# A change to a kernel

A Trainium2 kernel in raw Bass. Each change is traced through the code before it is run; then its result is given, and at the end why.

## The inputs

From the reference program:

~~~python
kernel_name = 'mk_perceiver_d2_seqx_r4_d91a01'
~~~

The reference program's inputs, by name, type and shape:

~~~text
x: float32 [2, 64, 256]
ctx_2048: float32 [2, 1024, 512]
L0_xattn_Wq: float32 [256, 1024]
L0_xattn_Wkv: float32 [512, 2048]
L0_xattn_null_kv: float32 [2, 64]
L0_xattn_Wout: float32 [1024, 256]
L0_xattn_ln_scale: float32 [256]
L0_xattn_ln_bias: float32 [256]
L0_attn_Wq: float32 [256, 256]
L0_attn_Wk: float32 [256, 256]
L0_attn_Wv: float32 [256, 256]
L0_attn_Wo: float32 [256, 256]
L0_attn_bo: float32 [256]
L0_attn_ln_g: float32 [256]
L0_attn_ln_b: float32 [256]
L0_attn_q_gamma: float32 [64]
L0_attn_k_gamma: float32 [64]
L0_ffn_gate_w1: float32 [256, 256]
L0_ffn_gate_b1: float32 [256]
L0_ffn_gate_w2: float32 [8, 256]
L0_ffn_gate_b2: float32 [8]
L0_ffn_W1: float32 [1024, 256]
L0_ffn_b1: float32 [1024]
L0_ffn_W2: float32 [256, 1024]
L0_ffn_b2: float32 [256]
L0_ffn_TW1: float32 [8, 1024, 256]
L0_ffn_Tb1: float32 [8, 1024]
L0_ffn_TW2: float32 [8, 256, 1024]
L0_ffn_Tb2: float32 [8, 256]
L1_xattn_w_qkv: float32 [768, 256]
L1_xattn_w_proj: float32 [256, 256]
L1_xattn_b_proj: float32 [256]
L1_attn_norm_w: float32 [256]
L1_attn_in_w: float32 [1288, 256]
L1_attn_conv_w: float32 [768, 4]
L1_attn_conv_b: float32 [768]
L1_attn_dt_bias: float32 [8]
L1_attn_A_log: float32 [8]
L1_attn_D_param: float32 [8]
L1_attn_gnorm_w: float32 [512]
L1_attn_out_w: float32 [256, 512]
L1_attn_scorer_w1: float32 [64, 256]
L1_attn_scorer_w2: float32 [1, 64]
L1_attn_summ_w: float32 [64, 256]
L1_attn_q_w: float32 [64, 256]
L1_attn_k_w: float32 [64, 64]
L1_attn_v_w: float32 [256, 64]
L1_attn_gate_w: float32 [256, 512]
L1_ffn_W1: float32 [8, 256, 1024]
L1_ffn_b1: float32 [8, 1024]
L1_ffn_W2: float32 [8, 1024, 256]
L1_ffn_b2: float32 [8, 256]
L1_ffn_Wr: float32 [256, 8]
L1_ffn_br: float32 [8]
~~~

## The kernel

This version passes the check below. Parts that the changes do not touch are left out, as marked.

~~~python
from contextlib import ExitStack
import concourse.bass as bass
import numpy as np
from concourse import mybir
ALU = mybir.AluOpType
ACT = mybir.ActivationFunctionType
F32 = mybir.dt.float32
F32R = mybir.dt.float32r
AX_X = mybir.AxisListType.X
P = 128
B, NQ, DIM = 2, 64, 256
TOK = B * NQ
NCTX, CTX = 1024, 512
KT = DIM // P
CT = CTX // P
KEYT = NCTX // P
H0, DH0 = 16, 64
INNER = H0 * DH0
PAIRS = H0 // 2
HA = 4
F, E = 1024, 8
FT = F // P
H1, DH1 = 16, 16
DIN, DST, NH, HD = 512, 128, 8, 64
CONV, TAPS = DIN + 2 * DST, 4
CHT = CONV // P
PAD = NQ + TAPS - 1
POOL, SD, RETDIM = 50, 64, 16
UNIT = 2048
UNITS = (["wq", "wk0", "wk1", "wv0", "wv1", "wout", "att", "f1b"] + [f"f1e{e}" for e in range(E)]
         + ["f2b"] + [f"f2e{e}" for e in range(E)] + ["xat", "mb1", "mb2", "mb3"]
         + [f"m1e{e}" for e in range(E)] + [f"m2e{e}" for e in range(E)])
RELEASE = {u: n + 1 for n, u in enumerate(UNITS)}
NR, NA, NB, NC = 4, 5, 4, 4
CONST = {}
COLS = {}
VECS = {}
def _lay(table, items):
    at = 0
    for name, n in items:
        table[name] = (at, at + n)
        at += n
    return at
NCONST = _lay(CONST, [("ident", P), ("ones", P), ("same", P), ("causal", P), ("tie", P), ("neg", P),
                      ("hmask", 8), ("neghalf", 1), ("dec", E), ("fold", NQ), ("headof", 2)])
NCOLS = _lay(COLS, [("gate_b1", KT), ("conv_w", CHT * TAPS), ("conv_b", CHT), ("nk", 1), ("gw2", KT * E),
                    ("wr", KT * E)])
NVECS = _lay(VECS, [("ln_scale", DIM), ("ln_bias", DIM), ("ln_g", DIM), ("ln_b", DIM), ("bo", DIM),
                    ("qk_gamma", 2 * DH0), ("gate_b2", E), ("nv", DH0), ("b_proj", DIM), ("norm_w", DIM),
                    ("gnorm_w", DIN), ("dt_bias", NH), ("A_log", NH), ("D_param", NH), ("sw2", SD), ("br", E)])
BIAS1, BIAS2 = (0, F), (F, F + DIM)
NROWS = F + DIM
N_RSQRT, RSQRT_QK = 11, 4
ROWT = B * PAIRS
GROUPS = ROWT // 2
CHUNKS, CHUNK = 16, 1024
TURN = PAIRS
SPLIT_AT = {0: (4, 5), 1: (6,), 2: (7,), TURN - 1: (8, 9), TURN: (12, 13), TURN + 1: (14,), TURN + 2: (15,)}
SPLIT_AT_Q = {(b, 2 * k + 1): n for b, first in ((0, 0), (1, 10)) for k, n in enumerate(range(first, 4 + 8 * b))}
def plan_places():
    last, plan = {}, []
    def put(unit, place, after=None):
        need = RELEASE[last[place]] if place in last else 0
        if after:
            need = max(need, RELEASE[after])
        last[place] = unit
        plan.append((unit, place, need))
# ... lines 68 to 74 left out
        put(unit, place, after="wout" if n < len(cycle) and place >= NR else None)
# ... lines 76 to 80 left out
PLAN = plan_places()
PLACE = {unit: place for unit, place, _ in PLAN}
LANDED = {unit: 16 * sum(1 for _, q, _ in PLAN[:n + 1] if q == place) for n, (unit, place, _) in enumerate(PLAN)}
def bc(ap, axis, n):
    shape = list(ap.shape)
    shape.insert(axis, n)
    return ap.unsqueeze(axis).to_broadcast(shape)
def cut(base, at, *free):
    n = 1
    for f in free:
        n *= f
    ap = base[:, at:at + n]
    if len(free) == 1:
        return ap
    axes = "abcd"[:len(free)]
    return ap.rearrange(f"p ({' '.join(axes)}) -> p {' '.join(axes)}", **dict(zip(axes, free)))
ONCE = {
    "tensor_made": [
        "null_ps", "out0_ps", "qkT_ps", "simA_ps", "ptA_ps", "pvA_ps", "outA_ps", "gh_ps", "g_ps",
        "qk1_ps", "v1_ps", "o1tok_ps", "out1_ps", "xbc_ps", "dt_ps", "z_ps", "decay_ps", "G_ps",
        "xs_ps", "ym_ps", "ygT_ps", "y_tok_ps", "sc_ps", "pq_ps", "km_ps", "vm_ps", "lg_ps",
        "scT_ps", "rank_ps", "pmT_ps", "ret_ps", "retT_ps", "gate_ps", "route_ps", "maskT_ps"],
    "scalar_made": [
        "sq_ready", "qkT_sb", "simA_exp", "ptA_sb", "gT_sb", "expA", "xbc_sbA", "dte",
        "conv_tanh", "z_tanh", "dtl", "ex_ready", "gm_ready", "ygT_sb", "pq_sb", "sct", "km_sb",
        "vm_sb", "pm_exp", "pmT_sb", "retT_sb", "gate_tanh", "rz", "maskT_sb"],
    "vector_made": [
        "null_sb", "nv_ready", "qk_ready", "simA_max", "probsA", "hm_ready", "k1_sb", "o1_ready", "xbc_sbV",
        "dtn_ready", "conv_done", "dtA_ready", "xs_act", "M_ready", "yg_ready", "scz", "scb_ready",
        "cmp_ready", "lmax", "pm_ready", "ret_sb", "mask_ready", "dm_ready", "rneg", "result"],
}
def perceiver_kernel(nc, x_in, ctx_in, ctxT_in, units_in, const_in, cols_in, vecs_in, rows_in, gate_in, out):
    with ExitStack() as stack:
        def sb(name, *free):
            return stack.enter_context(nc.sbuf_tensor(name, [P, *free], F32))
        names = {}
        def ev(name):
            if name not in names:
                names[name] = stack.enter_context(nc.semaphore(name))
            return names[name]
        ticked = {kind: [] for kind in ONCE}
        def made(name):
            kind = next(k for k, results in ONCE.items() if name in results)
            return ev(kind), ONCE[kind].index(name) + 1
        def tick(name):
            kind = next(k for k, results in ONCE.items() if name in results)
            ticked[kind].append(name)
            assert ticked[kind] == ONCE[kind][:len(ticked[kind])], "ONCE is not in the program's order"
            return ev(kind), 1
        with ExitStack() as pairs:
            def pair(name, *free):
                return [pairs.enter_context(nc.sbuf_tensor(name + half, [P, *free], F32R)) for half in ("_hi", "_lo")]
            CXT = pair("ctx_turned", CT, NCTX)
            CXN = pair("ctx_split", KEYT, CTX)
            QP = pair("q_keys", CT, PAIRS, P)
            PT = pair("probs_turned", KEYT, 2 * P)
        ctxmem = sb("ctxmem", (NB + NC) * UNIT)
        ctxT = cut(ctxmem, 0, B, KT, NCTX)
        ctxN = cut(ctxmem, B * KT * NCTX, B, KEYT, DIM)
        arena = sb("arena", 8 * UNIT)
        fixed = sb("fixed", NR * UNIT)
        pbuf = sb("pbuf", 4 * 1152)
        work = sb("work", PAIRS * TOK)
# ... lines 144 to 149 left out
        xn = sb("xn", DIM)
        xT = sb("xT", KT, TOK)
        vsb = sb("vsb", DIM)
        small = sb("small", 320)
        def c_(name):
            return const[:, CONST[name][0]:CONST[name][1]]
        def p_(name):
            return cols[:, COLS[name][0]:COLS[name][1]]
        def v_(name):
            return vecs[:, VECS[name][0]:VECS[name][1]]
        def unit(name):
            n = PLACE[name]
            if n < NR:
                return fixed[:, n * UNIT:(n + 1) * UNIT]
            if n < NR + NA:
                return arena[:, (n - NR) * UNIT:(n - NR + 1) * UNIT]
            n = (n - NR - NA + NC) % (NB + NC)
            return ctxmem[:, n * UNIT:(n + 1) * UNIT]
        ident = c_("ident")
        cw = p_("conv_w").rearrange("p (t k) -> p t k", t=CHT)
        W = [stack.enter_context(nc.psum_tensor(f"W{n}", [P, 1024], F32)) for n in range(4)]
        def bank(n):
            return W[n // 2][:, 512 * (n % 2):512 * (n % 2) + 512]
# ... lines 173 to 186 left out
        z1 = cut(small, 192, B * PAIRS, 2)
        z1s, rinv1 = cut(small, 224, B * PAIRS), cut(small, 240, B * PAIRS)
        dta, dtm, dtn, dte = (cut(small, 256 + 8 * n, NH) for n in range(4))
        dt, expA, dtA, dtAn = (cut(small, 128 + 8 * n, NH) for n in range(4))
# ... lines 191 to 200 left out
        QB = [cut(work, 0, PAIRS, P), cut(pbuf, 3072, PAIRS, P)]
        NVL = cut(vsb, 0, 2, DH0)
        DW = [cut(hn, P * n, 2, NQ) for n in range(2)]
        gatew = cut(pbuf, 4096, KT, DIM)
        scr = arena[:, NA * UNIT:]
        QK, QKT, PA = cut(scr, 0, 512), cut(scr, 512, 4, TOK), cut(scr, 1024, HA, TOK)
        SA, PTA, SQ = cut(scr, 1536, HA, NQ), cut(scr, 1792, HA, TOK), cut(scr, 2304, 512)
        XE = cut(scr, 0, E, KT, TOK)
        U, UT = cut(scr, 2048, F), cut(scr, 3072, FT, TOK)
        HG, HM, GT = cut(scr, 4096, KT, TOK), cut(scr, 4352, KT, B * E), cut(scr, 4400, TOK)
        DM, MASKT, ACC = cut(scr, 4096, E * TOK), cut(scr, 5120, TOK), cut(scr, 5248, DIM)
        QZ = cut(scr, 0, 2, B, 8, NQ)
        PT1 = [cut(scr, 2048 + 1152 * n, 9, TOK) for n in range(2)]
        SELF, O1, K1 = cut(scr, 4352, B, PAIRS, NQ), cut(scr, 5376, B, PAIRS, 2, DH1), cut(scr, 5888, 2, TOK)
        probs1 = cut(pbuf, 0, 4, 1152)
        Q1 = cut(work, 0, 2, TOK)
        XP, C1 = cut(scr, 0, CHT, B, PAD), cut(scr, 832, CHT, TOK)
        XC, TH = cut(scr, 1600, CHT, TOK), cut(scr, 2368, CHT * TOK)
        ZS, ZT, XS = cut(scr, 3136, DIN), cut(scr, 3648, DIN), cut(scr, 4160, DIN)
        DTX, Y2, GM = cut(scr, 4672, DIN), cut(scr, 5184, DIN), cut(scr, 5696, TOK)
        DX = cut(scr, 0, DIN)
        EX, MT = cut(pbuf, 0, NH, TOK), cut(pbuf, 1024, NH, TOK)
        YG, YGT = cut(pbuf, 2048, DIN), cut(pbuf, 2560, 4, TOK)
        PQ, KM, VM = cut(pbuf, 3072, 2, TOK), cut(pbuf, 3328, TOK), cut(pbuf, 3456, DIM)
        SCB, SCT, CMP, CMP2, KEEP, KEEPS = (cut(pbuf, 3712 + P * n, P) for n in range(6))
        LG, PEN, PM, PMT = (cut(work, P * n, P) for n in range(4))
        RET, RETT = cut(work, 512, DIM), cut(work, 768, KT, TOK)
# ... lines 228 to 233 left out
        def bank67(kind, n):
            return bank(6 + uses67.index((kind, n)) % 2)
        def qp_bank(b, j):
            ps = bank(j % 4) if b == 0 else bank67("ql_sb", PAIRS + j)
            return ps.rearrange("p (c m) -> p c m", c=CT)
        def chunk_of(n, part):
            k = n % 4
            return CXT[part][:, k, :] if n % 8 < 4 else CXN[part][:, 2 * k:2 * k + 2, :]
        def stage_of(n):
            return stage[n % 2] if n % 8 < 4 else stage[n % 2].rearrange("p (t c) -> p t c", t=2)
        def f32(ap):
            return ap.bitcast(F32)
# ... lines 246 to 250 left out
            def load(n):
                name, place, used = PLAN[n]
                if used:
                    sync.wait_ge(ev("units_used"), used)
                sync.dma_start(unit(name), units_in[UNITS.index(name)]).then_inc(ev(f"place{place}"), 16)
# ... lines 256 to 274 left out
            def load_chunk(n):
                b, k = n // 8, n % 4
                if n >= 2:
                    pool.wait_ge(ev("ctx_lo"), n - 1)
                if n % 8 < 4:
                    pool.dma_start(stage[n % 2], ctxT_in[b, k * P:(k + 1) * P]).then_inc(ev(f"chunk{n % 2}"), 16)
                else:
                    pool.dma_start(stage[n % 2].rearrange("p (t c) -> p t c", t=2),
                                   ctx_in[b, 2 * k * P:2 * (k + 1) * P].rearrange("(t p) c -> p t c", p=P))\
                        .then_inc(ev(f"chunk{n % 2}"), 16)
# ... lines 285 to 289 left out
                pool.tensor_tensor(dst, src, c_("neghalf").to_broadcast([P, wide]), ALU.pow)\
# ... lines 291 to 309 left out
        def _(act):
            turned = [0]
            def keep_xT(ps):
                turned[0] += 1
                act.wait_ge(ev("xT_ps"), turned[0])
                act.copy(xT[:, :, :], ps[:, 0:DIM].rearrange("p (k t) -> p k t", k=KT)).then_inc(ev("xT_sb"), 1)
            def hidden(n, func):
                for hf in range(2):
                    act.wait_ge(ev("pre_ps"), 2 * n + hf + 1)
                    act.activation(U[:, hf * 512:(hf + 1) * 512], bank(4 + hf), func).then_inc(ev("u_ready"), 1)
# ... lines 320 to 325 left out
            def keep_hi(n):
                act.wait_ge(ev(f"chunk{n % 2}"), 16 * (n // 2 + 1))
                if n == 8:
                    act.wait_ge(ev("sim_done"), TURN)
                if n == 12:
                    act.wait_ge(ev("op_ps"), CT * GROUPS // 2)
                act.copy(chunk_of(n, 0), stage_of(n)).then_inc(ev("ctx_hi"), 1)
            def keep_q_hi(b):
                if b:
                    act.wait_ge(ev("sim_done"), TURN)
                for j in range(PAIRS):
                    act.wait_ge(ev("qp_ps"), b * PAIRS + j + 1)
                    act.copy(QP[0][:, :, j, :], qp_bank(b, j)).then_inc(ev("qh_sb"), 1)
                    if (b, j) in SPLIT_AT_Q:
                        keep_hi(SPLIT_AT_Q[b, j])
            def keep_probs_hi(r):
                for c in range(2):
                    act.wait_ge(ev("pt_ps"), 2 * r + c + 1)
                    act.copy(PT[0][:, 4 * c:4 * c + 4, (r % 2) * P:(r % 2 + 1) * P],
                             bank(4 + c).rearrange("p (t m) -> p t m", t=4)).then_inc(ev("ph_sb"), 1)
            def keep_op(g):
                for c in range(CT):
                    act.wait_ge(ev("op_ps"), CT * g + c + 1)
                    if g >= 2 and c == 0:
                        act.wait_ge(ev("oT_ps"), g - 1)
                    act.copy(op[g % 2][:, c], bank67("op_sb", CT * g + c)[:, 0:2 * P].rearrange("p (h q) -> p h q", h=4))\
                        .then_inc(ev("op_sb"), 1)
            def softmax0(r):
                for n in SPLIT_AT.get(r, ()):
                    keep_hi(n)
                act.wait_ge(ev("negm_ready"), r + 1)
                if r >= 2:
                    act.wait_ge(ev("pt_ps"), 2 * (r - 1))
                act.activation(probs0[:, r % 2, :], W[r % 2][:, :], ACT.Exp, bias=negm[:, r:r + 1],
                               accum_out=stat[:, r, 1:2]).then_inc(ev("exp_done"), 1)
                act.activation(stat[:, r, 0:1], null_s[:, r:r + 1], ACT.Exp, bias=negm[:, r:r + 1])\
                    .then_inc(ev("p0_done"), 1)
                act.wait_ge(ev("rinv_ready"), r + 1)
                act.mul(probs0[:, r % 2, :], probs0[:, r % 2, :], rinv0[:, r:r + 1]).then_inc(ev("probs_ready"), 1)
# ... lines 365 to 381 left out
            act.wait_ge(ev("qkv_ps"), 1)
            act.activation(SQ, bank(2), ACT.Square).then_inc(*tick("sq_ready"))
            act.wait_ge(ev("qkv_ps"), 2)
            act.copy(vsb[:, :], bank(3)[:, 0:DIM]).then_inc(ev("v_sb"), 1)
            act.wait_ge(*made("qkT_ps"))
            act.copy(QKT, bank(4).rearrange("p (t m) -> p t m", t=4)).then_inc(*tick("qkT_sb"))
            act.wait_ge(*made("simA_max"))
            act.activation(SA, SA, ACT.Exp, scale=DH0 ** -0.5).then_inc(*tick("simA_exp"))
            act.wait_ge(*made("ptA_ps"))
            act.copy(PTA, bank(7).rearrange("p (t m) -> p t m", t=4)).then_inc(*tick("ptA_sb"))
            keep_xT(bank(1))
            keep_xT(bank(0))
# ... lines 394 to 398 left out
            act.wait_ge(ev("gT_ps"), 1)
            act.copy(GT[0:E + 1, :], bank(3)[0:E + 1, 0:TOK]).then_inc(*tick("gT_sb"))
            hidden(0, ACT.Gelu_apprx_tanh)
            keep_xT(bank(4))
            act.wait_ge(*made("v1_ps"))
            act.copy(vsb[:, :], bank(6)[:, 0:DIM]).then_inc(ev("v_sb"), 1)
            act.wait_ge(ev("self_ps"), 1)
            act.copy(SELF[:, 0], bank(4).rearrange("p (j q) -> p j q", j=PAIRS)).then_inc(ev("self_sb"), 1)
            act.wait_ge(ev("pads_zero"), 4)
            for r in range(ROWT + 2):
                if r >= 2:
                    q = r - 2
                    for n, (t, bk) in enumerate(((0, 4), (6, 7))):
                        act.wait_ge(ev("pt1_ps"), 3 * q + (1, 3)[n])
                        if q >= 2:
                            act.wait_ge(ev("pv1_ps"), q - 1)
                        act.copy(PT1[q % 2][:, t:t + 3, :], bank(bk)[:, 0:3 * P].rearrange("p (t m) -> p t m", t=3))\
                            .then_inc(ev("pt1_sbA"), 1)
                if r < ROWT:
# ... lines 418 to 420 left out
                    if r >= 4:
                        act.wait_ge(ev("pt1_ps"), 3 * (r - 3))
                    act.activation(probs1[:, r % 4, 0:NCTX], W[r % 2][:, :], ACT.Exp, bias=negm[:, m:m + 1],
                                   accum_out=z1[:, m, 0:1]).then_inc(ev("exp1_ctx"), 1)
                    act.activation(probs1[:, r % 4, NCTX + NQ * b:NCTX + NQ * (b + 1)], SELF[:, b, j, :], ACT.Exp,
                                   bias=negm[:, m:m + 1], accum_out=z1[:, m, 1:2]).then_inc(ev("exp1_done"), 1)
            keep_xT(bank(4))
            act.activation(expA, v_("A_log"), ACT.Exp).then_inc(*tick("expA"))
            keep_xT(bank(0))
            act.wait_ge(*made("xbc_ps"))
            act.copy(XP[:, 4:6, :, TAPS - 1:], bank(3)[:, 0:2 * TOK].rearrange("p (t b q) -> p t b q", t=2, b=B))\
                .then_inc(*tick("xbc_sbA"))
            act.wait_ge(*made("xbc_sbA"))
            act.wait_ge(*made("xbc_sbV"))
            for t in range(CHT):
                act.activation(C1[:, t, :].rearrange("p (b q) -> p b q", b=B), XP[:, t, :, TAPS - 1:], ACT.Identity,
                               bias=p_("conv_b")[:, t:t + 1], scale=cw[:, t, TAPS - 1:TAPS]).then_inc(ev("tap3"), 1)
            act.wait_ge(*made("dtn_ready"))
            act.activation(dte, dtn, ACT.Exp).then_inc(*tick("dte"))
            act.wait_ge(*made("conv_done"))
            act.activation(TH, C1.rearrange("p t m -> p (t m)"), ACT.Tanh, scale=0.5).then_inc(*tick("conv_tanh"))
            act.wait_ge(*made("z_ps"))
            act.activation(ZT, bank(4), ACT.Tanh, scale=0.5).then_inc(*tick("z_tanh"))
            act.wait_ge(*made("dte"))
            act.activation(dte, dte, ACT.Ln, bias=1.0).then_inc(*tick("dtl"))
            act.wait_ge(*made("decay_ps"))
            act.activation(EX, W[1][:, :].rearrange("p (h t) -> p h t", h=NH), ACT.Exp).then_inc(*tick("ex_ready"))
            act.wait_ge(*made("G_ps"))
            act.mul(GM, bank(6)[:, 0:TOK], 0.25).then_inc(*tick("gm_ready"))
            act.wait_ge(*made("ygT_ps"))
            act.copy(YGT, bank(0).rearrange("p (t m) -> p t m", t=4)).then_inc(*tick("ygT_sb"))
            keep_xT(bank(0))
            act.wait_ge(*made("pq_ps"))
            act.copy(PQ[0:SD], bank(2)[0:SD, 0:2 * TOK].rearrange("p (n t) -> p n t", n=2)).then_inc(*tick("pq_sb"))
            act.wait_ge(*made("scz"))
            act.activation(sct, scz, ACT.Tanh, scale=0.5).then_inc(*tick("sct"))
            act.wait_ge(*made("km_ps"))
            act.copy(KM[0:SD, :], bank(3)[0:SD, 0:TOK]).then_inc(*tick("km_sb"))
            act.wait_ge(*made("vm_ps"))
            act.copy(VM, bank(4)[:, 0:DIM]).then_inc(*tick("vm_sb"))
            act.wait_ge(*made("lmax"))
            act.activation(PM, LG, ACT.Exp, bias=lmax, accum_out=zsum).then_inc(*tick("pm_exp"))
            act.wait_ge(*made("pmT_ps"))
            act.copy(PMT, bank(0)[:, 0:P]).then_inc(*tick("pmT_sb"))
            act.wait_ge(*made("retT_ps"))
            act.copy(RETT, bank(3)[:, 0:DIM].rearrange("p (k t) -> p k t", k=KT)).then_inc(*tick("retT_sb"))
            act.wait_ge(*made("gate_ps"))
            act.activation(GTH, bank(6)[:, 0:DIM], ACT.Tanh, scale=0.5).then_inc(*tick("gate_tanh"))
# ... lines 469 to 479 left out
        def _(dve):
            steps, asked, given = [0], [0], [0]
            def step(ins):
                steps[0] += 1
                ins.then_inc(ev("vector_step"), 1)
                dve.wait_ge(ev("vector_step"), steps[0])
            def rsqrt(ins):
                asked[0] += 1
                ins.then_inc(ev("var_ready"), 1)
                dve.wait_ge(ev("rstd_ready"), asked[0])
            def norm(src, dst, eps):
                step(dve.bn_stats(st6, src))
                step(dve.bn_aggr(mv, st6))
                rsqrt(dve.tensor_scalar(ve, mv[:, 1:2], eps, None, ALU.add))
                return dve.tensor_scalar(dst, src, mv[:, 0:1], rstd, ALU.subtract, ALU.mult)
            def give(ins):
                given[0] += 1
                ins.then_inc(ev("xn_ready"), 1)
            def use_hidden(n):
                for hf in range(2):
                    dve.wait_ge(ev("uT_ps"), 2 * n + hf + 1)
                    dve.tensor_copy(UT[:, 4 * hf:4 * hf + 4, :], bank(6 + hf).rearrange("p (t m) -> p t m", t=4))\
                        .then_inc(ev("uT_sb"), 1)
# ... lines 503 to 512 left out
            def keep_lo(n):
                dve.wait_ge(ev("ctx_hi"), n + 1)
                dve.tensor_tensor(chunk_of(n, 1), stage_of(n), f32(chunk_of(n, 0)), ALU.subtract)\
                    .then_inc(ev("ctx_lo"), 1)
            def keep_q_lo(b):
                for j in range(PAIRS):
                    dve.wait_ge(ev("qh_sb"), b * PAIRS + j + 1)
                    dve.tensor_tensor(QP[1][:, :, j, :], qp_bank(b, j), f32(QP[0][:, :, j, :]), ALU.subtract)\
                        .then_inc(ev("ql_sb"), 1)
                    if (b, j) in SPLIT_AT_Q:
                        keep_lo(SPLIT_AT_Q[b, j])
            def keep_probs_lo(r):
                for c in range(2):
                    dve.wait_ge(ev("ph_sb"), 2 * r + c + 1)
                    at = (slice(None), slice(4 * c, 4 * c + 4), slice((r % 2) * P, (r % 2 + 1) * P))
                    dve.tensor_tensor(PT[1][at], bank(4 + c).rearrange("p (t m) -> p t m", t=4), f32(PT[0][at]),
                                      ALU.subtract).then_inc(ev("pl_sb"), 1)
            def keep_heads(g):
                dve.wait_ge(ev("oT_ps"), g + 1)
                b, j = g // (GROUPS // B), 2 * (g % (GROUPS // B))
                dve.tensor_copy(oT0[:, j:j + 2, b * NQ:(b + 1) * NQ],
                                bank67("oT_sb", g)[:, 0:P].rearrange("p (j q) -> p j q", j=2)).then_inc(ev("oT_sb"), 1)
            def softmax0(r):
                dve.wait_ge(ev("sim_done"), r + 1)
                step(dve.tensor_reduce(mx[:, r % 2:r % 2 + 1], W[r % 2][:, :], AX_X, ALU.max))
                dve.tensor_scalar(negm[:, r:r + 1], mx[:, r % 2:r % 2 + 1], null_s[:, r:r + 1], -1.0, ALU.max, ALU.mult)\
                    .then_inc(ev("negm_ready"), 1)
                for n in SPLIT_AT.get(r, ()):
                    keep_lo(n)
                dve.wait_ge(ev("p0_done"), r + 1)
                z = zs[:, r % 2:r % 2 + 1]
                step(dve.tensor_tensor(z, stat[:, r, 0:1], stat[:, r, 1:2], ALU.add))
                dve.reciprocal(rinv0[:, r:r + 1], z).then_inc(ev("rinv_ready"), 1)
            def null_probs(g):
                dve.wait_ge(ev("rinv_ready"), 2 * g + 2)
                step(dve.tensor_tensor(w_null[:, 2 * g:2 * g + 2], stat[:, 2 * g:2 * g + 2, 0], rinv0[:, 2 * g:2 * g + 2],
                                       ALU.mult))
                if g >= 2:
                    dve.wait_ge(ev("oT_ps"), g - 1)
                dve.tensor_tensor(DW[g % 2], bc(c_("fold"), 1, 2), bc(w_null[:, 2 * g:2 * g + 2], 2, NQ), ALU.mult)\
                    .then_inc(ev("dw_ready"), 1)
            keep_q_lo(0)
            dve.wait_ge(*made("null_ps"))
            dve.tensor_copy(null_s, bank(5)[:, 0:ROWT]).then_inc(*tick("null_sb"))
# ... lines 557 to 603 left out
            dve.tensor_tensor(SA, SA, bc(smax, 2, NQ), ALU.subtract).then_inc(*tick("simA_max"))
# ... lines 605 to 608 left out
            for b in range(B):
                lo, hi = b * NQ, (b + 1) * NQ
                ins = dve.tensor_tensor(PA[lo:hi, :, lo:hi], SA[lo:hi], bc(srec[lo:hi], 2, NQ), ALU.mult)
            ins.then_inc(*tick("probsA"))
            dve.wait_ge(*made("pvA_ps"))
            give(dve.tensor_copy(xn[:, :], bank(0)[:, 0:DIM]))
# ... lines 615 to 620 left out
            dve.tensor_tensor(HM.rearrange("p k (b e) -> p k b e", b=B),
                              bc(p_("gw2").rearrange("p (k e) -> p k e", k=KT), 2, B), bc(hmean, 3, E), ALU.mult)\
                .then_inc(*tick("hm_ready"))
            dve.wait_ge(*made("g_ps"))
            step(dve.scalar_tensor_tensor(out=gmix, in0=bank(2)[:, 0:B * E].rearrange("p (b e) -> p b e", b=B),
                                          scalar=1.0 / NQ, in1=bc(v_("gate_b2"), 1, B), op0=ALU.mult, op1=ALU.add))
            dve.tensor_copy(gtok[0:NQ, 0:E], gmix[0:NQ, 0, :]).then_inc(ev("gtok_ready"), 1)
            dve.tensor_copy(gtok[NQ:P, 0:E], gmix[NQ:P, 1, :]).then_inc(ev("gtok_ready"), 1)
            dve.tensor_copy(gtok[:, E:E + 1], c_("ones")[:, 0:1]).then_inc(ev("gtok_ready"), 1)
            for e in range(E):
                dve.tensor_tensor(XE[:, e].rearrange("p k (b s) -> p k b s", b=B),
                                  xT[:, :, :].rearrange("p k (b s) -> p k b s", b=B),
                                  bc(bc(gmix[:, :, e], 1, KT), 3, NQ), ALU.mult).then_inc(ev("xe_ready"), 1)
            use_hidden(0)
            for n in range(E + 1):
# ... lines 636 to 643 left out
            step(dve.tensor_tensor(x[:, :], x[:, :], v_("b_proj"), ALU.add))
            dve.wait_ge(*made("qk1_ps"))
            step(dve.tensor_copy(Q1, bank(5)[:, 0:2 * TOK].rearrange("p (i t) -> p i t", i=2)))
            dve.tensor_copy(K1, bank(5)[:, 2 * TOK:].rearrange("p (i t) -> p i t", i=2)).then_inc(*tick("k1_sb"))
            for i in range(2):
                for b in range(B):
                    dve.tensor_tensor(QZ[:, i, b], bc(Q1[:, i, b * NQ:(b + 1) * NQ], 1, 8), bc(c_("hmask"), 2, NQ),
                                      ALU.mult).then_inc(ev("qz_ready"), 1)
            dve.wait_ge(ev("self_ps"), 2)
            dve.tensor_copy(SELF[:, 1], bank(7).rearrange("p (j q) -> p j q", j=PAIRS)).then_inc(ev("self_sb"), 1)
            dve.wait_ge(ev("self_sb"), 2)
            step(dve.tensor_reduce(selfmax, SELF.rearrange("p b j q -> p (b j) q"), AX_X, ALU.max))
            for r in range(ROWT + 2):
                if r < ROWT:
                    m = (r % 2) * PAIRS + r // 2
                    dve.wait_ge(ev("sim1_done"), r + 1)
                    step(dve.tensor_reduce(mx[:, r % 2:r % 2 + 1], W[r % 2][:, :], AX_X, ALU.max))
                    dve.tensor_scalar(negm[:, m:m + 1], mx[:, r % 2:r % 2 + 1], selfmax[:, m:m + 1], -1.0, ALU.max, ALU.mult)\
                        .then_inc(ev("negm1_ready"), 1)
                if r >= 2:
                    q = r - 2
                    dve.wait_ge(ev("pt1_ps"), 3 * q + 2)
                    if q >= 2:
                        dve.wait_ge(ev("pv1_ps"), q - 1)
                    dve.tensor_copy(PT1[q % 2][:, 3:6, :], bank(5)[:, 0:3 * P].rearrange("p (t m) -> p t m", t=3))\
                        .then_inc(ev("pt1_sbV"), 1)
            dve.wait_ge(ev("exp1_done"), ROWT)
            step(dve.tensor_tensor(z1s, z1[:, :, 0], z1[:, :, 1], ALU.add))
            step(dve.reciprocal(rinv1, z1s))
            dve.wait_ge(ev("pv1_ps"), ROWT)
            dve.tensor_tensor(O1.rearrange("p b j h d -> p (b j) (h d)"), bank(6).rearrange("p (m n) -> p m n", m=ROWT),
                              bc(rinv1, 2, 2 * DH1), ALU.mult).then_inc(*tick("o1_ready"))
            dve.wait_ge(*made("o1tok_ps"))
            give(dve.tensor_copy(xn[:, :], bank(0)[:, 0:DIM]))
            dve.wait_ge(*made("out1_ps"))
            step(dve.tensor_tensor(x[:, :], bank(1)[:, 0:DIM], x[:, :], ALU.add))
            step(norm(x[:, :], hn[:, :], 1e-5))
            step(dve.tensor_tensor_reduce(out=xn[:, :], in0=hn[:, :], in1=hn[:, :], scale=1.0, scalar=0.0,
                                          op0=ALU.mult, op1=ALU.add, accum_out=ms))
            rsqrt(dve.tensor_scalar(ve, ms, 1.0 / DIM, 1e-5, ALU.mult, ALU.add))
            give(dve.scalar_tensor_tensor(out=xn[:, :], in0=hn[:, :], scalar=rstd, in1=v_("norm_w"), op0=ALU.mult,
                                          op1=ALU.mult))
            step(dve.tensor_tensor(x[:, :], x[:, :], hn[:, :], ALU.add))
            dve.wait_ge(*made("xbc_ps"))
            dve.wait_ge(ev("xp_zero"), 1)
            dve.tensor_copy(XP[:, 0:4, :, TAPS - 1:], bank(2).rearrange("p (t b q) -> p t b q", t=4, b=B))\
                .then_inc(*tick("xbc_sbV"))
            dve.wait_ge(*made("dt_ps"))
            step(dve.tensor_tensor(dta, bank(5)[:, 0:NH], v_("dt_bias"), ALU.add))
            step(dve.tensor_scalar(dneg, dta, -1.0, None, ALU.mult))
            dve.tensor_tensor(dtn, dta, dneg, ALU.min).then_inc(*tick("dtn_ready"))
            step(dve.tensor_scalar(dtm, dta, 0.0, None, ALU.max))
            dve.wait_ge(*made("xbc_sbA"))
            for k in range(TAPS - 1):
                for t in range(CHT):
# ... lines 699 to 708 left out
            step(dve.tensor_tensor(dtAn, dt, expA, ALU.mult))
            dve.tensor_scalar(dtA, dtAn, -1.0, None, ALU.mult).then_inc(*tick("dtA_ready"))
            dve.wait_ge(*made("conv_tanh"))
            dve.scalar_tensor_tensor(out=XC.rearrange("p t m -> p (t m)"), in0=TH, scalar=1.0,
# ... lines 713 to 777 left out
            step(dve.scalar_tensor_tensor(out=req, in0=rl, scalar=rmax, in1=c_("dec"), op0=ALU.is_equal, op1=ALU.mult))
# ... lines 779 to 803 left out
        def _(pe):
            turned = [0]
            def need(u):
                pe.wait_ge(ev(f"place{PLACE[u]}"), LANDED[u])
            def turn_x(dst, src, let_go=False):
                turned[0] += 1
                pe.wait_ge(ev("xn_ready"), turned[0])
                mm = pe.transpose(dst[:, 0:P], src[:, 0:P], ident)
                if let_go:
                    mm.then_inc(ev("units_used"), 1)
                pe.transpose(dst[:, P:2 * P], src[:, P:2 * P], ident).then_inc(ev("xT_ps"), 1)
                pe.wait_ge(ev("xT_sb"), turned[0])
# ... lines 816 to 856 left out
            def turn_probs(r):
                pe.wait_ge(ev("probs_ready"), r + 1)
                for c in range(2):
                    if r == 0:
                        pe.wait_ge(*made("null_sb"))
                    else:
                        pe.wait_ge(ev("pl_sb"), 2 * r - 1 + c)
                    for t in range(4):
                        mm = pe.transpose(bank(4 + c)[:, t * P:(t + 1) * P],
                                          probs0[:, r % 2, (4 * c + t) * P:(4 * c + t + 1) * P], ident)
                    mm.then_inc(ev("pt_ps"), 1)
            def free67(kind, n):
                at = uses67.index((kind, n))
                if at >= 2:
                    before, m = uses67[at - 2]
                    pe.wait_ge(ev(before), m + 1)
                return bank67(kind, n)
# ... lines 874 to 934 left out
            def project_out(pairs):
                for j in pairs:
                    mm = pe.matmul(bank(0)[:, 0:DIM], oT0[:, j, :], wo[:, j, :], start=(j == 0), stop=(j == PAIRS - 1))
                    if j == PAIRS - 2:
                        mm.then_inc(ev("units_used"), 1)
                return mm
# ... lines 941 to 986 left out
            def layer1(u, lhs, start):
                w = unit(u).rearrange("p (k n) -> p k n", k=KT)
                need(u)
                for hf in range(2):
                    for k in range(KT):
                        mm = pe.matmul(bank(4 + hf), lhs(k), w[:, k, hf * 512:(hf + 1) * 512],
                                       start=start and k == 0, stop=False)
                mm.then_inc(ev("units_used"), 1)
# ... lines 995 to 1007 left out
            def finish_layer1(lhs, n):
                for hf in range(2):
                    pe.matmul(bank(4 + hf), lhs, bias_rows[0:n, 512 * hf:512 * (hf + 1)], start=False, stop=True)\
                        .then_inc(ev("pre_ps"), 1)
            def turn_hidden(n):
                for hf in range(2):
                    pe.wait_ge(ev("u_ready"), 2 * n + hf + 1)
                    for t in range(4):
                        mm = pe.transpose(bank(6 + hf)[:, t * P:(t + 1) * P],
                                          U[:, (4 * hf + t) * P:(4 * hf + t + 1) * P], ident)
                    mm.then_inc(ev("uT_ps"), 1)
            def layer2(u, n):
                w = unit(u).rearrange("p (t n) -> p t n", t=FT)
                need(u)
                if n % (E + 1) >= 4:
                    pe.wait_ge(ev("y_used"), n - 3)
                for t in range(FT):
                    mm = pe.matmul(bank(n % (E + 1) % 4)[:, 0:DIM], UT[:, t, :], w[:, t, :], start=(t == 0),
                                   stop=(t == FT - 1 and u != "f2b"))
                    if t == 0 and u[:3] == "f2e" and u != "f2e0":
                        mm.then_inc(ev("units_used"), 1)
                return mm
# ... lines 1030 to 1041 left out
            for i in range(4):
                for k in range(KT):
                    mm = pe.matmul(bank(5)[:, i * P:(i + 1) * P], wx[:, k, i * P:(i + 1) * P], xT[:, k, :],
                                   start=(k == 0), stop=(k == KT - 1))
            mm.then_inc(*tick("qk1_ps"))
            for k in range(KT):
                mm = pe.matmul(bank(6)[:, 0:DIM], xT[:, k, :], wx[:, k, 512:768], start=(k == 0), stop=(k == KT - 1))
            mm.then_inc(*tick("v1_ps"))
            pe.wait_ge(*made("k1_sb"))
            pe.wait_ge(ev("qz_ready"), 4)
            pe.wait_ge(ev("v_sb"), 2)
# ... lines 1053 to 1059 left out
            def sim1(r):
                b, j = r % 2, r // 2
                i, jj = j // 4, j % 4
                if r >= 2:
                    pe.wait_ge(ev("exp1_done"), r - 1)
                for kh in range(2):
                    mm = pe.matmul(W[r % 2][:, kh * 512:(kh + 1) * 512],
                                   QZ[:, i, b, 2 * jj:2 * jj + 2, :].rearrange("p h q -> p (h q)"),
                                   ctxT[:, b, i, kh * 512:(kh + 1) * 512], start=True, stop=True)
                mm.then_inc(ev("sim1_done"), 1)
            def turn1(r):
                pe.wait_ge(ev("exp1_done"), r + 1)
                for c in range(3):
                    if r >= 1:
                        pe.wait_ge(ev("pt1_sb" + "AVA"[c]), (2 * r if c != 1 else r))
                    elif c == 0:
                        pe.wait_ge(ev("self_sb"), 2)
                    for t in range(3):
                        mm = pe.transpose(bank((4, 5, 7)[c])[:, t * P:(t + 1) * P],
                                          probs1[:, r % 4, (3 * c + t) * P:(3 * c + t + 1) * P], ident)
                    mm.then_inc(ev("pt1_ps"), 1)
            def attend1(r):
                b, j = r % 2, r // 2
                pe.wait_ge(ev("pt1_sbA"), 2 * (r + 1))
                pe.wait_ge(ev("pt1_sbV"), r + 1)
                for t in range(9):
                    rhs = ctxN[:, b, t, 32 * j:32 * j + 32] if t < 8 else vsb[:, 32 * j:32 * j + 32]
                    mm = pe.matmul(bank(6)[:, (b * PAIRS + j) * 32:(b * PAIRS + j + 1) * 32], PT1[r % 2][:, t, :], rhs,
                                   start=(t == 0), stop=(t == 8))
                mm.then_inc(ev("pv1_ps"), 1)
            pe.wait_ge(ev("ctxT_in"), 16 * B)
            pe.wait_ge(ev("ctxN_in"), 16 * B)
            for r in range(ROWT + 3):
                if r < ROWT:
                    sim1(r)
                if 2 <= r < ROWT + 2:
                    turn1(r - 2)
                if r >= 3:
                    attend1(r - 3)
            pe.wait_ge(*made("o1_ready"))
            for hh in range(2):
                for b in range(B):
                    mm = pe.matmul(bank(0)[b * NQ:(b + 1) * NQ, 0:DIM].rearrange("p (j h d) -> p h j d", j=PAIRS, h=2)[:, hh],
                                   ident[:, hh * NQ:(hh + 1) * NQ], O1[:, b, :, hh, :], start=True, stop=True)
            mm.then_inc(*tick("o1tok_ps"))
            turn_x(bank(4), xn)
            for k in range(KT):
                mm = pe.matmul(bank(1)[:, 0:DIM], xT[:, k, :], wp[:, k, :], start=(k == 0), stop=(k == KT - 1))
            mm.then_inc(*tick("out1_ps"))
            turn_x(bank(0), xn, let_go=True)
            need("mb1")
            wx = unit("mb1")[:, 0:KT * CONV].rearrange("p (k n) -> p k n", k=KT)
            wd = unit("mb1")[:, KT * CONV:KT * (CONV + NH)].rearrange("p (k n) -> p k n", k=KT)
            need("mb2")
# ... lines 1114 to 1117 left out
            for t in range(CHT):
                for k in range(KT):
                    mm = pe.matmul(W[1][:, t * P:(t + 1) * P], wx[:, k, t * P:(t + 1) * P], xT[:, k, :],
                                   start=(k == 0), stop=(k == KT - 1))
            mm.then_inc(*tick("xbc_ps"))
            for k in range(KT):
                mm = pe.matmul(bank(5)[:, 0:NH], xT[:, k, :], wd[:, k, :], start=(k == 0), stop=(k == KT - 1))
            mm.then_inc(*tick("dt_ps"))
            for k in range(KT):
                mm = pe.matmul(bank(4), xT[:, k, :], wz[:, k, :], start=(k == 0), stop=(k == KT - 1))
                if k == 0:
                    mm.then_inc(ev("units_used"), 1)
            mm.then_inc(*tick("z_ps"))
            pe.wait_ge(*made("dtA_ready"))
            for h in range(NH):
                bk = bank(2 + h // 4)
                if h == 0:
                    pe.wait_ge(*made("xbc_sbA"))
                    pe.wait_ge(*made("xbc_sbV"))
                if h % 4 == 0:
                    pe.matmul(bk, ident, bc(c_("neg"), 1, 4), start=True, stop=False, skip_group_check=True)
                ps = bk[:, (h % 4) * P:(h % 4 + 1) * P]
                pe.matmul(ps, dtA[:, h:h + 1].to_broadcast([P, P]), c_("causal"), start=False, stop=False, skip_group_check=True)
                mm = pe.matmul(ps, c_("causal"), dtAn[:, h:h + 1].to_broadcast([P, P]), start=False, stop=(h % 4 == 3), skip_group_check=True)
            mm.then_inc(*tick("decay_ps"))
            pe.wait_ge(*made("xs_act"))
            pe.matmul(bank(6)[:, 0:P], XC[:, 4, :], XC[:, 5, :], start=True, stop=True).then_inc(*tick("G_ps"))
            for t in range(4):
                mm = pe.transpose(bank(1)[:, t * P:(t + 1) * P], XC[:, t, :], ident)
# ... lines 1147 to 1225 left out
def _unit(*parts):
    flat = []
    for a, rows in parts:
        tiles = a.shape[0] // rows
        a = a.reshape(tiles, rows, a.shape[1]).transpose(1, 0, 2).reshape(rows, -1)
        flat.append(a if rows == P else np.concatenate([a, np.zeros((P - rows, a.shape[1]), a.dtype)]))
    a = np.concatenate(flat, axis=1)
    return np.concatenate([a, np.zeros((P, UNIT - a.shape[1]), a.dtype)], axis=1)
def _columns(a):
    return a.reshape(a.shape[0] // P, P, -1).transpose(1, 0, 2).reshape(P, -1)
# ... lines 1236 to 1254 left out
def _lay_constants():
    t = np.arange(P)
    same = (t[:, None] // NQ == t[None, :] // NQ)
    causal = same & (t[:, None] <= t[None, :])
    c = {"ident": np.eye(P), "ones": np.ones((P, P)), "same": same, "causal": causal,
         "tie": same & (t[:, None] < t[None, :]), "neg": np.where(causal, 0.0, -1e30),
         "hmask": np.where(t[:, None] // DH1 == np.arange(8)[None, :], DH1 ** -0.5, 0.0),
         "neghalf": np.full((P, 1), -0.5), "dec": np.tile(np.arange(E, 0, -1), (P, 1)),
         "fold": t[:, None] % NQ == np.arange(NQ)[None, :], "headof": t[:, None] // DH0 == np.arange(2)[None, :]}
    return np.concatenate([np.asarray(c[name], np.float32) for name in CONST], axis=1)
def kernel(**inputs):
    import concourse.bacc as bacc
    from concourse.bass_utils import run_bass_kernel_spmd as run
    i = {name: np.asarray(a) for name, a in inputs.items()}
    nk = i["L0_xattn_null_kv"][0][:, None]
    c = {"gate_b1": _columns(i["L0_ffn_gate_b1"]), "conv_w": _columns(i["L1_attn_conv_w"]),
         "conv_b": _columns(i["L1_attn_conv_b"]), "nk": np.concatenate([nk, nk]),
         "gw2": _columns(i["L0_ffn_gate_w2"].T), "wr": _columns(i["L1_ffn_Wr"])}
    v = {"ln_scale": i["L0_xattn_ln_scale"], "ln_bias": i["L0_xattn_ln_bias"], "ln_g": i["L0_attn_ln_g"],
         "ln_b": i["L0_attn_ln_b"], "bo": i["L0_attn_bo"],
         "qk_gamma": np.concatenate([i["L0_attn_q_gamma"], i["L0_attn_k_gamma"]]), "gate_b2": i["L0_ffn_gate_b2"],
         "nv": i["L0_xattn_null_kv"][1], "b_proj": i["L1_xattn_b_proj"], "norm_w": i["L1_attn_norm_w"],
         "gnorm_w": i["L1_attn_gnorm_w"], "dt_bias": i["L1_attn_dt_bias"], "A_log": i["L1_attn_A_log"],
         "D_param": i["L1_attn_D_param"], "sw2": i["L1_attn_scorer_w2"][0], "br": i["L1_ffn_br"]}
    biases = np.concatenate([
        np.concatenate([i["L0_ffn_Tb1"], i["L0_ffn_b1"][None]]), i["L1_ffn_b1"]])
    biases2 = np.concatenate([np.concatenate([i["L0_ffn_Tb2"], i["L0_ffn_b2"][None]]), i["L1_ffn_b2"]])
    arrays = {
        "x": i["x"].reshape(TOK, DIM),
        "ctx": i["ctx_2048"],
        "ctxT": i["ctx_2048"].transpose(0, 2, 1),
        "units": _lay_units(i),
        "constants": _lay_constants(),
        "columns": np.concatenate([c[name] for name in COLS], axis=1),
        "vectors": np.concatenate([v[name] for name in VECS]),
        "bias_rows_in": np.concatenate([biases, biases2], axis=1),
        "gate_w1": _columns(i["L0_ffn_gate_w1"].T).reshape(P, KT, DIM),
    }
    arrays = {name + "_dram": np.ascontiguousarray(a) for name, a in arrays.items()}
    nc = bacc.Bacc("TRN2", target_bir_lowering=False, num_devices=1)
    args = [nc.dram_tensor(name, a.shape, mybir.dt.from_np(a.dtype), kind="ExternalInput").ap()
            for name, a in arrays.items()]
    result = nc.dram_tensor("result_dram", (TOK, DIM), F32, kind="ExternalOutput").ap()
    perceiver_kernel(nc, *args, result)
    r = run(nc, [arrays], core_ids=[0])
    return r.results[0]["result_dram"].reshape(B, NQ, DIM)
~~~

## The check

Each version is built for the chip and then run in the instruction-level simulator with its race detector on. The run must end, and the outputs must be finite and agree with the reference within bounds. A version can fail by a data race, a semaphore race, a deadlock, NaN or inf, wrong values, a read of memory that it has not written, or a refusal by the build. The simulator fills memory that was never written with NaN and refuses most reads of bytes that still belong to an earlier tile.

## Change 1, to the kernel above

~~~diff
--- before.py
+++ after.py
@@ -31,7 +31,7 @@
          + ["f2b"] + [f"f2e{e}" for e in range(E)] + ["xat", "mb1", "mb2", "mb3"]
          + [f"m1e{e}" for e in range(E)] + [f"m2e{e}" for e in range(E)])
 RELEASE = {u: n + 1 for n, u in enumerate(UNITS)}
-NR, NA, NB, NC = 4, 5, 4, 4
+NR, NA, NB, NC = 4, 5, 3, 4
 CONST = {}
 COLS = {}
 VECS = {}
@@ -42,7 +42,8 @@
         at += n
     return at
 NCONST = _lay(CONST, [("ident", P), ("ones", P), ("same", P), ("causal", P), ("tie", P), ("neg", P),
-                      ("hmask", 8), ("neghalf", 1), ("dec", E), ("fold", NQ), ("headof", 2)])
+                      ("hmask", 8), ("neghalf", 1), ("dec", E), ("fold", NQ), ("headof", 2), ("sum4", 2 * 32),
+                      ("ownhead", 32)])
 NCOLS = _lay(COLS, [("gate_b1", KT), ("conv_w", CHT * TAPS), ("conv_b", CHT), ("nk", 1), ("gw2", KT * E),
                     ("wr", KT * E)])
 NVECS = _lay(VECS, [("ln_scale", DIM), ("ln_bias", DIM), ("ln_g", DIM), ("ln_b", DIM), ("bo", DIM),
@@ -97,15 +98,15 @@
 ONCE = {
     "tensor_made": [
         "null_ps", "out0_ps", "qkT_ps", "simA_ps", "ptA_ps", "pvA_ps", "outA_ps", "gh_ps", "g_ps",
-        "qk1_ps", "v1_ps", "o1tok_ps", "out1_ps", "xbc_ps", "dt_ps", "z_ps", "decay_ps", "G_ps",
+        "qk1_ps", "v1_ps", "rb_ps", "o1T_ps", "out1_ps", "xbc_ps", "dt_ps", "z_ps", "decay_ps", "G_ps",
         "xs_ps", "ym_ps", "ygT_ps", "y_tok_ps", "sc_ps", "pq_ps", "km_ps", "vm_ps", "lg_ps",
         "scT_ps", "rank_ps", "pmT_ps", "ret_ps", "retT_ps", "gate_ps", "route_ps", "maskT_ps"],
     "scalar_made": [
-        "sq_ready", "qkT_sb", "simA_exp", "ptA_sb", "gT_sb", "expA", "xbc_sbA", "dte",
+        "sq_ready", "qkT_sb", "simA_exp", "ptA_sb", "gT_sb", "rb_sb", "expA", "xbc_sbA", "dte",
         "conv_tanh", "z_tanh", "dtl", "ex_ready", "gm_ready", "ygT_sb", "pq_sb", "sct", "km_sb",
         "vm_sb", "pm_exp", "pmT_sb", "retT_sb", "gate_tanh", "rz", "maskT_sb"],
     "vector_made": [
-        "null_sb", "nv_ready", "qk_ready", "simA_max", "probsA", "hm_ready", "k1_sb", "o1_ready", "xbc_sbV",
+        "null_sb", "nv_ready", "qk_ready", "simA_max", "probsA", "hm_ready", "k1_sb", "rsel_ready", "o1_ready", "xbc_sbV",
         "dtn_ready", "conv_done", "dtA_ready", "xs_act", "M_ready", "yg_ready", "scz", "scb_ready",
         "cmp_ready", "lmax", "pm_ready", "ret_sb", "mask_ready", "dm_ready", "rneg", "result"],
 }
@@ -134,7 +135,7 @@
             CXN = pair("ctx_split", KEYT, CTX)
             QP = pair("q_keys", CT, PAIRS, P)
             PT = pair("probs_turned", KEYT, 2 * P)
-        ctxmem = sb("ctxmem", (NB + NC) * UNIT)
+        ctxmem = sb("ctxmem", 8 * UNIT)
         ctxT = cut(ctxmem, 0, B, KT, NCTX)
         ctxN = cut(ctxmem, B * KT * NCTX, B, KEYT, DIM)
         arena = sb("arena", 8 * UNIT)
@@ -211,9 +212,11 @@
         DM, MASKT, ACC = cut(scr, 4096, E * TOK), cut(scr, 5120, TOK), cut(scr, 5248, DIM)
         QZ = cut(scr, 0, 2, B, 8, NQ)
         PT1 = [cut(scr, 2048 + 1152 * n, 9, TOK) for n in range(2)]
-        SELF, O1, K1 = cut(scr, 4352, B, PAIRS, NQ), cut(scr, 5376, B, PAIRS, 2, DH1), cut(scr, 5888, 2, TOK)
+        SELF, K1 = cut(scr, 4352, B, PAIRS, NQ), cut(scr, 5888, 2, TOK)
+        Q1 = cut(scr, 5376, 2, TOK)
+        PV = cut(ctxmem, (NB + NC) * UNIT, ROWT, P)
+        RSEL, RB, OT1 = cut(work, 0, ROWT, 32), cut(work, 512, KT, TOK), cut(work, 768, KT, TOK)
         probs1 = cut(pbuf, 0, 4, 1152)
-        Q1 = cut(work, 0, 2, TOK)
         XP, C1 = cut(scr, 0, CHT, B, PAD), cut(scr, 832, CHT, TOK)
         XC, TH = cut(scr, 1600, CHT, TOK), cut(scr, 2368, CHT * TOK)
         ZS, ZT, XS = cut(scr, 3136, DIN), cut(scr, 3648, DIN), cut(scr, 4160, DIN)
@@ -424,7 +427,8 @@
                                    accum_out=z1[:, m, 0:1]).then_inc(ev("exp1_ctx"), 1)
                     act.activation(probs1[:, r % 4, NCTX + NQ * b:NCTX + NQ * (b + 1)], SELF[:, b, j, :], ACT.Exp,
                                    bias=negm[:, m:m + 1], accum_out=z1[:, m, 1:2]).then_inc(ev("exp1_done"), 1)
-            keep_xT(bank(4))
+            act.wait_ge(*made("rb_ps"))
+            act.copy(RB, bank(1)[:, 0:DIM].rearrange("p (i t) -> p i t", i=KT)).then_inc(*tick("rb_sb"))
             act.activation(expA, v_("A_log"), ACT.Exp).then_inc(*tick("expA"))
             keep_xT(bank(0))
             act.wait_ge(*made("xbc_ps"))
@@ -653,30 +657,37 @@
             dve.tensor_copy(SELF[:, 1], bank(7).rearrange("p (j q) -> p j q", j=PAIRS)).then_inc(ev("self_sb"), 1)
             dve.wait_ge(ev("self_sb"), 2)
             step(dve.tensor_reduce(selfmax, SELF.rearrange("p b j q -> p (b j) q"), AX_X, ALU.max))
-            for r in range(ROWT + 2):
+            for r in range(ROWT + 4):
                 if r < ROWT:
                     m = (r % 2) * PAIRS + r // 2
                     dve.wait_ge(ev("sim1_done"), r + 1)
                     step(dve.tensor_reduce(mx[:, r % 2:r % 2 + 1], W[r % 2][:, :], AX_X, ALU.max))
                     dve.tensor_scalar(negm[:, m:m + 1], mx[:, r % 2:r % 2 + 1], selfmax[:, m:m + 1], -1.0, ALU.max, ALU.mult)\
                         .then_inc(ev("negm1_ready"), 1)
-                if r >= 2:
+                if 2 <= r < ROWT + 2:
                     q = r - 2
                     dve.wait_ge(ev("pt1_ps"), 3 * q + 2)
                     if q >= 2:
                         dve.wait_ge(ev("pv1_ps"), q - 1)
                     dve.tensor_copy(PT1[q % 2][:, 3:6, :], bank(5)[:, 0:3 * P].rearrange("p (t m) -> p t m", t=3))\
                         .then_inc(ev("pt1_sbV"), 1)
-            dve.wait_ge(ev("exp1_done"), ROWT)
-            step(dve.tensor_tensor(z1s, z1[:, :, 0], z1[:, :, 1], ALU.add))
-            step(dve.reciprocal(rinv1, z1s))
-            dve.wait_ge(ev("pv1_ps"), ROWT)
-            dve.tensor_tensor(O1.rearrange("p b j h d -> p (b j) (h d)"), bank(6).rearrange("p (m n) -> p m n", m=ROWT),
-                              bc(rinv1, 2, 2 * DH1), ALU.mult).then_inc(*tick("o1_ready"))
-            dve.wait_ge(*made("o1tok_ps"))
-            give(dve.tensor_copy(xn[:, :], bank(0)[:, 0:DIM]))
+                if r >= 4:
+                    q = r - 4
+                    dve.wait_ge(ev("pv1_ps"), q + 1)
+                    dve.tensor_copy(PV[:, (q % 2) * PAIRS + q // 2, :], bank(6)[:, (q % 4) * P:(q % 4 + 1) * P])\
+                        .then_inc(ev("pv1_sb"), 1)
+                if r == ROWT:
+                    dve.wait_ge(ev("exp1_done"), ROWT)
+                    step(dve.tensor_tensor(z1s, z1[:, :, 0], z1[:, :, 1], ALU.add))
+                    step(dve.reciprocal(rinv1, z1s))
+                    dve.tensor_tensor(RSEL, bc(rinv1, 2, 32), bc(c_("ownhead"), 1, ROWT), ALU.mult)\
+                        .then_inc(*tick("rsel_ready"))
+            dve.wait_ge(*made("rb_sb"))
+            dve.wait_ge(*made("o1T_ps"))
+            dve.tensor_tensor(OT1, bank(0)[:, 0:DIM].rearrange("p (i t) -> p i t", i=KT), RB, ALU.mult)\
+                .then_inc(*tick("o1_ready"))
             dve.wait_ge(*made("out1_ps"))
-            step(dve.tensor_tensor(x[:, :], bank(1)[:, 0:DIM], x[:, :], ALU.add))
+            step(dve.tensor_tensor(x[:, :], bank(2)[:, 0:DIM], x[:, :], ALU.add))
             step(norm(x[:, :], hn[:, :], 1e-5))
             step(dve.tensor_tensor_reduce(out=xn[:, :], in0=hn[:, :], in1=hn[:, :], scale=1.0, scalar=0.0,
                                           op0=ALU.mult, op1=ALU.add, accum_out=ms))
@@ -1082,10 +1093,13 @@
                 b, j = r % 2, r // 2
                 pe.wait_ge(ev("pt1_sbA"), 2 * (r + 1))
                 pe.wait_ge(ev("pt1_sbV"), r + 1)
+                if r >= 4:
+                    pe.wait_ge(ev("pv1_sb"), r - 3)
                 for t in range(9):
-                    rhs = ctxN[:, b, t, 32 * j:32 * j + 32] if t < 8 else vsb[:, 32 * j:32 * j + 32]
-                    mm = pe.matmul(bank(6)[:, (b * PAIRS + j) * 32:(b * PAIRS + j + 1) * 32], PT1[r % 2][:, t, :], rhs,
-                                   start=(t == 0), stop=(t == 8))
+                    v = ctxN[:, b, t, 32 * j:32 * j + 32] if t < 8 else vsb[:, 32 * j:32 * j + 32]
+                    at = 32 * (t % 4)
+                    mm = pe.matmul(bank(6)[at:at + 32, (r % 4) * P:(r % 4 + 1) * P], v, PT1[r % 2][:, t, :],
+                                   start=(t < 4), stop=(t > 4))
                 mm.then_inc(ev("pv1_ps"), 1)
             pe.wait_ge(ev("ctxT_in"), 16 * B)
             pe.wait_ge(ev("ctxN_in"), 16 * B)
@@ -1096,15 +1110,25 @@
                     turn1(r - 2)
                 if r >= 3:
                     attend1(r - 3)
+            pe.wait_ge(*made("rsel_ready"))
+            blocks = [(i, b) for i in range(KT) for b in range(B)]
+            for n, (i, b) in enumerate(blocks):
+                for jj in range(4):
+                    mm = pe.matmul(bank(1)[32 * jj:32 * jj + 32, n * NQ:(n + 1) * NQ], RSEL[:, b * PAIRS + 4 * i + jj, :],
+                                   c_("fold"), start=True, stop=True)
+            mm.then_inc(*tick("rb_ps"))
+            pe.wait_ge(ev("pv1_sb"), ROWT)
+            sum4 = c_("sum4").rearrange("p (h m) -> p h m", h=2)
+            for n, (i, b) in enumerate(blocks):
+                for hh in range(2):
+                    for jj in range(4):
+                        mm = pe.matmul(bank(0)[32 * jj:32 * jj + 32, n * NQ:(n + 1) * NQ], sum4[:, hh, :],
+                                       PV[:, b * PAIRS + 4 * i + jj, hh * NQ:(hh + 1) * NQ],
+                                       start=(hh == 0), stop=(hh == 1))
+            mm.then_inc(*tick("o1T_ps"))
             pe.wait_ge(*made("o1_ready"))
-            for hh in range(2):
-                for b in range(B):
-                    mm = pe.matmul(bank(0)[b * NQ:(b + 1) * NQ, 0:DIM].rearrange("p (j h d) -> p h j d", j=PAIRS, h=2)[:, hh],
-                                   ident[:, hh * NQ:(hh + 1) * NQ], O1[:, b, :, hh, :], start=True, stop=True)
-            mm.then_inc(*tick("o1tok_ps"))
-            turn_x(bank(4), xn)
             for k in range(KT):
-                mm = pe.matmul(bank(1)[:, 0:DIM], xT[:, k, :], wp[:, k, :], start=(k == 0), stop=(k == KT - 1))
+                mm = pe.matmul(bank(2)[:, 0:DIM], OT1[:, k, :], wp[:, k, :], start=(k == 0), stop=(k == KT - 1))
             mm.then_inc(*tick("out1_ps"))
             turn_x(bank(0), xn, let_go=True)
             need("mb1")
@@ -1260,7 +1284,9 @@
          "tie": same & (t[:, None] < t[None, :]), "neg": np.where(causal, 0.0, -1e30),
          "hmask": np.where(t[:, None] // DH1 == np.arange(8)[None, :], DH1 ** -0.5, 0.0),
          "neghalf": np.full((P, 1), -0.5), "dec": np.tile(np.arange(E, 0, -1), (P, 1)),
-         "fold": t[:, None] % NQ == np.arange(NQ)[None, :], "headof": t[:, None] // DH0 == np.arange(2)[None, :]}
+         "fold": t[:, None] % NQ == np.arange(NQ)[None, :], "headof": t[:, None] // DH0 == np.arange(2)[None, :],
+         "sum4": np.concatenate([(t[:, None] % 32 == np.arange(32)) & (np.arange(32) // DH1 == hh) for hh in range(2)], 1),
+         "ownhead": t[:, None] // NQ == np.arange(32)[None, :] // DH1}
     return np.concatenate([np.asarray(c[name], np.float32) for name in CONST], axis=1)
 def kernel(**inputs):
     import concourse.bacc as bacc
~~~

### Trace

1. The diff, hunk by hunk.
- NB 4 to 3: the unit places in ctxmem drop to 7.
- CONST gains sum4 and ownhead.
- ONCE: o1tok_ps becomes rb_ps, o1T_ps; rb_sb and rsel_ready are added.
- ctxmem stays 8*UNIT.
- O1 goes; Q1 moves to scr 5376; PV takes ctxmem from 7*UNIT; RSEL, RB, OT1 go into work.
- ScalarE: keep_xT(bank(4)) is replaced by a copy of bank(1) to RB.
- VectorE: the loop runs to ROWT+4, copies bank(6) slots to PV, forms RSEL at r == ROWT and OT1 from bank(0); x reads bank(2).
- attend1: operands swapped, output at partitions 32*(t%4), columns (r%4)*P, wait on pv1_sb.
- TensorE: rb matmuls to bank(1), o1T matmuls to bank(0), out1 to bank(2); turn_x(bank(4)) goes.
- Host: sum4, ownhead defined.

2. Where does PV lie? PV covers columns 14336..16384 of ctxmem, 16*128 = 2048, inside the tensor. ctxT covers 0..B*KT*NCTX = 0..4096. ctxN covers 4096..4096+2*8*256 = 8192. PV overlaps neither. `unit()` gives n = (n-NR-NA+NC) % 7: places 9, 10, 11 map to slots 4, 5, 6, and places 12..15 to slots 0..3. Slot 7 belongs to no unit, so no DMA writes into PV. How plan_places reassigns units is left out and not guessed.

3. Are the accumulation flags in attend1 right? t=0..3 write quadrants 0..3 with start. t=4 adds to quadrant 0 without stop; t=5, 6, 7 stop quadrants 1..3; t=8 stops quadrant 0. The Trainium skill, "PSUM — Partial Sum Buffer", states that a start clears bits over the bank only on the quadrants written, and never clears data. Each quadrant has one open group, and earlier slots keep their finished sums. Operands: v is [128,32], PT1 is [128,128], and output partitions 0/32/64/96 are column-tile starts. Legal.

4. Slot reuse in bank(6). attend1(r) writes slot r%4. The copy of q=r-4 read it last. `pe.wait_ge(ev("pv1_sb"), r - 3)` needs r-3 copies, q=0..r-4. At r=4 the wait is for 1, at r=15 for 12. The same bytes are ordered.

5. Does the bank as a whole stay with one engine at a time? In the passing code VectorE read bank(6) once, after `pv1_ps >= ROWT`, when all writes had finished. Now the copy of q reads `bank(6)[:, (q % 4) * P:(q % 4 + 1) * P]` on all 128 partitions, after only `pv1_ps >= q + 1`. That means attend1(q) is done.
- q=0: the copy stands in VectorE trip r=4, after the PT1 copy of q=2, which waits `pt1_ps >= 8`, reached in turn1(2).
- TensorE trip r=4 runs sim1(4), turn1(2), attend1(1). attend1(1) waits pt1_sbA >= 4 and pt1_sbV >= 2. turn1(2) has already needed both. r=1 < 4, so there is no pv1_sb wait.
- attend1(1) then writes bank(6) columns 128..256 on all four quadrants, just after turn1(2). The VectorE copy reads columns 0..128 of the same bank, just after turn1(2).

6. Does any chain order the copy of q=0 against attend1(1)? After it: the copy waits pv1_ps >= 1, and the preceding PT1 copy waits `pv1_ps >= q - 1` = 1. Neither needs attend1(1). Before it: attend1(1) needs pt1_sbV 2, incremented in VectorE trip 3, before the copy is issued. Neither direction is closed.
- Middle, q=8: the copy waits pv1_ps >= 9. attend1(9) waits pv1_sb >= 6 and pt1_sbV >= 10 (trip 11); the copy is in trip 12. Unordered again.
- Last pair, q=14 against attend1(15): pv1_sb >= 12 only.
The PSUM page states that a TensorE write and a VectorE read on the same bank and quadrant collide even at disjoint columns, and that PSUM is guarded by bank × quadrant, not by address. This is a PSUM bank conflict with no ordering, on every trip from q=0 to q=14.

7. Can the new waits deadlock? Copy q (VectorE trip q+4) needs attend1(q) (TensorE trip q+3). That needs pt1_sbV q+1 (trip q+2) and pv1_sb q-3 (trip q). Both come earlier in VectorE order. The negm of trip r needs sim1(r), which follows attend1(r-4), needing pv1_sb r-7. At r=16, `exp1_done >= 16` needs negm of trip 15, already issued. rsel_ready is ticked at trip 16 and awaited by TensorE after attend1(15). pv1_sb reaches 16 at trip 19. No cycle forms.

8. turn_x and keep_xT counts. One give(), one keep_xT and one turn_x are removed together, so xn_ready, xT_ps and xT_sb stay matched. Tick order on each engine follows the new ONCE lists: rsel_ready before o1_ready, rb_sb before expA, rb_ps, o1T_ps, out1_ps.

9. Banks 0, 1, 2 after the loop. Banks 0 and 1 are W[0], last read by the exp of r=14; bank 2 is W[1], read at r=15. rsel_ready follows `exp1_done >= ROWT`, attached to the later ScalarE activation of r=15; turn1(15) waits the same count. The max reductions precede rsel_ready with a step. ScalarE reads bank(1) while TensorE writes bank(0): different banks. xbc matmuls overwrite W[1] only after turn_x, whose xn_ready follows the step that reads bank(2). turn_x(bank(0)) follows o1_ready, which closes the OT1 read.

10. New SBUF names. RSEL 0..512, RB 512..768, OT1 768..1024 fill work's 1024 columns exactly, each written before its read under rsel_ready, rb_sb and o1_ready. Q1 at 5376..5632 overlaps ACC (5248..5504); the uses of ACC are in omitted lines. Q1 lies clear of SELF (ending 5376) and K1 (5888). PV is read after `pv1_sb >= ROWT`.

11. Values. PV partition 32*at+c holds a partial sum for channel c, column (h,q). sum4[:, hh] picks p%32 == m with m//16 == hh, summing four partials from the head's columns. Output partition 32*jj+m, block n=(i,b), gives the layout (i, b*64+q). Channel 32*(4i+jj)+m = 128i+32jj+m matches wp. RB[m,q] = Σ_p rinv1[p]·(p//64 == m//16)·(p%64 == q) is the reciprocal for the right head. The o1T groups: four starts on four quadrants, then four accumulations. The arithmetic agrees.

12. Weighing. Values, counts, space and the deadlock check close. The one printed fault is steps 5 and 6: the VectorE read of one slot of bank(6) against the TensorE write of the next slot, with no semaphore between them, first at copy q=0 against attend1(1). The missing order holds on every schedule and arises before the later blocks. The bytes are disjoint, so a pass remains possible if only addresses were compared, but the check counts bank conflicts. The forecast is a data race in the form of a PSUM bank conflict.

Verdict before the run: it fails with a data race (chance of passing: 17 in 100).

### Result

The version failed with a data race.

~~~text
PsumBankConflict: PSUM bank conflict (core 0): DVE READ(W3) and the earlier PE WRITE(W3) both use PSUM bank 6, partitions 0-31, and nothing orders them: the earlier instruction is PE instruction #1759 and engine DVE is only synchronized with PE instructions through #1747.
Prior Instruction I-3592 :  PE Matmult out=[dt.float32@W3_set+128:[[1024, 32], [1, 128]]] in=[dt.float32@arena_set+14464:[[16384, 128], [1, 128]], dt.float32@vsb_set:[[256, 128], [1, 32]]] start_tensor_calc=False stop_tensor_calc=True tile_size=(128, 32) tile_position=(0, 0)  update:S[pv1_ps]++1
Current Instruction I-1269 : DVE TensorCopy wait:S[pv1_ps]>=1 out=[dt.float32@ctxmem_set+14336:[[16384, 128], [1, 128]]] in=[dt.float32@W3_set:[[1024, 128], [1, 128]]]  update:S[pv1_sb]++1
~~~

## Trying a fix

Steps 5 and 6 found it. PE `Matmult` I-3592 at `W3_set+128`, reading `vsb`, is the t=8 product of `attend1(1)`; DVE I-1269, waiting `pv1_ps>=1`, is copy q=0. `attend1(r)` must wait for copy r-1, because bank 6 is guarded whole, not by slot.

~~~diff
--- before.py
+++ after.py
@@ -1094,6 +1094,6 @@
                 pe.wait_ge(ev("pt1_sbA"), 2 * (r + 1))
                 pe.wait_ge(ev("pt1_sbV"), r + 1)
-                if r >= 4:
-                    pe.wait_ge(ev("pv1_sb"), r - 3)
+                if r >= 1:
+                    pe.wait_ge(ev("pv1_sb"), r)
                 for t in range(9):
                     v = ctxN[:, b, t, 32 * j:32 * j + 32] if t < 8 else vsb[:, 32 * j:32 * j + 32]
~~~

Copy q follows `attend1(q)` by `pv1_ps`, and `attend1(q+1)` now follows copy q by `pv1_sb`, so bank 6 has one user at a time. The risk is a deadlock: copy q in VectorE trip q+4 needs `sim1(q+4)` and `turn1(q+2)`, both issued before `attend1(q+1)` in TensorE trip q+4, so no cycle forms. The last pair holds too. What remains is a fault in later blocks or left-out lines that the conflict hid. Chance of passing: 86 in 100.

The patched version passed the check.

The run confirms that ordering `attend1(r)` after copy r-1 clears the conflict with no deadlock and correct values in the simulator; the patched version was not run on a chip. The patch cures the fault; the only overlap of `attend1(q+1)` with copy q that it removes is the collision itself. "`attend1(r)` must wait for copy r-1" is too strong: a copy placed after several attends would do if the next attend waited for it.

## Why change 1 failed

The rule comes from the Trainium skill, "PSUM — Partial Sum Buffer": a TensorE write and a VectorE read on one bank × quadrant collide even at disjoint columns. Before the change, `dve.wait_ge(ev("pv1_ps"), ROWT)` held the one VectorE read of these results until every attend had ended.

On a chip, two such accesses that overlap in time end with status 1004, and the colliding reader mostly gets wrong data (not run on this kernel).

The trace in hindsight. Steps 5 and 6 decided it. Step 6 could have gone one further: copy q and `attend1(q+2)` were unordered too, for q=0 to 13, since the latest VectorE step that this attend waits for is `pt1_sbV` >= q+3, given in trip q+4 before the copy. The patch orders this pair as well. The run reported only the first pair; the others follow from the code.

One index in step 11 is false: `at = 32 * (t % 4)` is already a partition offset, so the PV partition is at+c, not 32*at+c; the step's conclusion does not change.

The result settles the doubt of step 12: the check compares banks and partitions, not only addresses. Step 2 left the reassignment of units in `plan_places` unseen, and step 10 left the overlap of Q1 with ACC open on omitted lines. The patched version keeps both unchanged and passes, so neither fails the check.

To carry over. When a change rotates column slots inside one PSUM bank and evacuates them one at a time, check that each read is ordered against the matmuls into the other slots of that bank × quadrant, not only against reuse of the same slot.
